# MoE routing tables and padding: overlapping last tiles with a row mask in place of per-expert pad writes

A Trainium2 kernel in raw Bass, reviewed for correctness before it was run.

## The reference

~~~python
import numpy as np
import jax
import jax.numpy as jnp
def _softmax(x, axis=-1):
    return jax.nn.softmax(x, axis=axis)
def _gelu(x):
    return jax.nn.gelu(x, approximate=True)
def _silu(x):
    return jax.nn.silu(x)
def _sigmoid(x):
    return jax.nn.sigmoid(x)
def _layernorm(x, axis=-1, eps=1e-05):
    m = jnp.mean(x, axis=axis, keepdims=True)
    v = jnp.var(x, axis=axis, keepdims=True)
    return (x - m) / jnp.sqrt(v + eps)
def _scatter_add(tgt, idx, src, axis=0):
    return tgt.at[idx].add(src)
def _segment_sum(src, seg, n):
    return jax.ops.segment_sum(src, seg, n)
kernel_name = 'mk_adaln_d1_jaxref_r4_c97d4c'
def setup_inputs(seed: int=0):
    np.random.seed(seed)
    _w = jnp.asarray
    def _L0_attn_setup():
        import jax, jax.numpy as jnp
        import numpy as np
        B, S, D, F = (8, 512, 256, 768)
        EPS = 1e-06
        def _rmsnorm(x, w):
            rms = jax.lax.rsqrt(jnp.mean(x * x, axis=-1, keepdims=True) + EPS)
            return x * rms * w
        def _scan_causal(x_scan, a):
            def step(h, inp):
                xs, at = inp
                h = at * h + xs
                return (h, h)
            xs_t = jnp.swapaxes(x_scan, 0, 1)
            a_t = jnp.swapaxes(a, 0, 1)
            h0 = jnp.zeros(x_scan.shape[::2], dtype=x_scan.dtype)
            _, out = jax.lax.scan(step, h0, (xs_t, a_t))
            return jnp.swapaxes(out, 0, 1)
        key = jax.random.key(seed)
        ks = jax.random.split(key, 12)
        sd = 1.0 / np.sqrt(D)
        sf = 1.0 / np.sqrt(F)
        return {'x': jax.random.normal(ks[0], (B, S, D), dtype=jnp.float32), 'rms_mix_w': jnp.ones((D,), jnp.float32), 'rms_ffn_w': jnp.ones((D,), jnp.float32), 'Wg': jax.random.uniform(ks[1], (D, D), jnp.float32, -sd, sd), 'bg': jax.random.uniform(ks[2], (D,), jnp.float32, -sd, sd), 'Wv': jax.random.uniform(ks[3], (D, D), jnp.float32, -sd, sd), 'bv': jax.random.uniform(ks[4], (D,), jnp.float32, -sd, sd), 'Wd': jax.random.uniform(ks[5], (D, D), jnp.float32, -sd, sd), 'bd': jnp.full((D,), 1.0, jnp.float32), 'W_gate': jax.random.uniform(ks[6], (F, D), jnp.float32, -sd, sd), 'W_up': jax.random.uniform(ks[7], (F, D), jnp.float32, -sd, sd), 'W_out': jax.random.uniform(ks[8], (D, F), jnp.float32, -sf, sf)}
    _L0_attn_in = _L0_attn_setup()
    def _L0_ffn_setup():
        import jax, jax.numpy as jnp
        import numpy as np
        D = 256
        F = 704
        E = 8
        TOP_K = 2
        key = jax.random.key(seed)
        ks = jax.random.split(key, 6)
        std = 0.02
        x = jax.random.normal(ks[0], (2, 512, D), dtype=jnp.float32)
        router_w = jax.random.normal(ks[1], (D, E), dtype=jnp.float32) * std
        w1 = jax.random.normal(ks[2], (E, D, F), dtype=jnp.float32) * std
        v1 = jax.random.normal(ks[3], (E, D, F), dtype=jnp.float32) * std
        w2 = jax.random.normal(ks[4], (E, F, D), dtype=jnp.float32) * std
        bias = jnp.zeros((D,), dtype=jnp.float32)
        return {'x': x, 'router_w': router_w, 'w1': w1, 'v1': v1, 'w2': w2, 'bias': bias}
    _L0_ffn_in = _L0_ffn_setup()
    _L0_c = _w((lambda *s: np.random.randn(*s).astype(np.float32) * 0.05)(2, 256))
    _L0_wmod = _w((lambda *s: np.random.randn(*s).astype(np.float32) * 0.05)(256, 6 * 256) * 256 ** (-0.5))
    _d = {'L0_attn_x': _L0_attn_in['x'], 'L0_attn_rms_mix_w': _L0_attn_in['rms_mix_w'], 'L0_attn_rms_ffn_w': _L0_attn_in['rms_ffn_w'], 'L0_attn_Wg': _L0_attn_in['Wg'], 'L0_attn_bg': _L0_attn_in['bg'], 'L0_attn_Wv': _L0_attn_in['Wv'], 'L0_attn_bv': _L0_attn_in['bv'], 'L0_attn_Wd': _L0_attn_in['Wd'], 'L0_attn_bd': _L0_attn_in['bd'], 'L0_attn_W_gate': _L0_attn_in['W_gate'], 'L0_attn_W_up': _L0_attn_in['W_up'], 'L0_attn_W_out': _L0_attn_in['W_out'], 'L0_ffn_router_w': _L0_ffn_in['router_w'], 'L0_ffn_w1': _L0_ffn_in['w1'], 'L0_ffn_v1': _L0_ffn_in['v1'], 'L0_ffn_w2': _L0_ffn_in['w2'], 'L0_ffn_bias': _L0_ffn_in['bias'], 'L0_c': _L0_c, 'L0_wmod': _L0_wmod}
    _x0 = _d['L0_attn_x']
    _d['L0_attn_x'] = jax.random.normal(jax.random.fold_in(jax.random.key(seed), 1), (2, 2048, 256), dtype=_x0.dtype)
    del _x0
    return _d
def reference(L0_attn_x, L0_attn_rms_mix_w, L0_attn_rms_ffn_w, L0_attn_Wg, L0_attn_bg, L0_attn_Wv, L0_attn_bv, L0_attn_Wd, L0_attn_bd, L0_attn_W_gate, L0_attn_W_up, L0_attn_W_out, L0_ffn_router_w, L0_ffn_w1, L0_ffn_v1, L0_ffn_w2, L0_ffn_bias, L0_c, L0_wmod):
    def _L0_attn_ref(x, rms_mix_w, rms_ffn_w, Wg, bg, Wv, bv, Wd, bd, W_gate, W_up, W_out):
        import jax, jax.numpy as jnp
        import numpy as np
        B, S, D, F = (8, 512, 256, 768)
        EPS = 1e-06
        def _rmsnorm(x, w):
            rms = jax.lax.rsqrt(jnp.mean(x * x, axis=-1, keepdims=True) + EPS)
            return x * rms * w
        def _scan_causal(x_scan, a):
            def step(h, inp):
                xs, at = inp
                h = at * h + xs
                return (h, h)
            xs_t = jnp.swapaxes(x_scan, 0, 1)
            a_t = jnp.swapaxes(a, 0, 1)
            h0 = jnp.zeros(x_scan.shape[::2], dtype=x_scan.dtype)
            _, out = jax.lax.scan(step, h0, (xs_t, a_t))
            return jnp.swapaxes(out, 0, 1)
        xn = _rmsnorm(x, rms_mix_w)
        g = jnp.einsum('bsd,ed->bse', xn, Wg) + bg
        v = jnp.einsum('bsd,ed->bse', xn, Wv) + bv
        d = jnp.einsum('bsd,ed->bse', xn, Wd) + bd
        x_scan = jax.nn.sigmoid(g) * jnp.tanh(v)
        a = 0.001 + 0.998 * jax.nn.sigmoid(d)
        x = x + _scan_causal(x_scan, a)
        xn = _rmsnorm(x, rms_ffn_w)
        gate = jax.nn.silu(jnp.einsum('bsd,fd->bsf', xn, W_gate))
        up = jnp.einsum('bsd,fd->bsf', xn, W_up)
        x = x + jnp.einsum('bsf,df->bsd', gate * up, W_out)
        return x
    def _L0_ffn_ref(x, router_w, w1, v1, w2, bias):
        import jax, jax.numpy as jnp
        import numpy as np
        D = 256
        F = 704
        E = 8
        TOP_K = 2
        B, S, d = x.shape
        xt = x.reshape(B * S, d)
        scores = jax.nn.softmax(xt @ router_w, axis=-1)
        expert_weights, expert_idx = jax.lax.top_k(scores, TOP_K)
        h = jax.nn.gelu(jnp.einsum('td,edf->tef', xt, w1), approximate=False) * jnp.einsum('td,edf->tef', xt, v1)
        y = jnp.einsum('tef,efd->ted', h, w2)
        yk = jnp.take_along_axis(y, expert_idx[:, :, None], axis=1)
        out = jnp.sum(expert_weights[:, :, None] * yk, axis=1) + bias
        return out.reshape(B, S, d)
    x = L0_attn_x
    mod = (_silu(L0_c) @ L0_wmod).reshape(L0_c.shape[0], 6, 1, -1)
    sa, ca, ga, sb, cb, gb = (mod[:, 0], mod[:, 1], mod[:, 2], mod[:, 3], mod[:, 4], mod[:, 5])
    ga = (2 * (ga >= 0) - 1) * jnp.maximum(jnp.abs(ga), 0.25)
    gb = (2 * (gb >= 0) - 1) * jnp.maximum(jnp.abs(gb), 0.25)
    h = _layernorm(x, axis=-1) * (1 + ca) + sa
    x = x + ga * _L0_attn_ref(h, L0_attn_rms_mix_w, L0_attn_rms_ffn_w, L0_attn_Wg, L0_attn_bg, L0_attn_Wv, L0_attn_bv, L0_attn_Wd, L0_attn_bd, L0_attn_W_gate, L0_attn_W_up, L0_attn_W_out)
    h = _layernorm(x, axis=-1) * (1 + cb) + sb
    x = x + gb * _L0_ffn_ref(h, L0_ffn_router_w, L0_ffn_w1, L0_ffn_v1, L0_ffn_w2, L0_ffn_bias)
    return x
_drawn_inputs = setup_inputs
def setup_inputs(seed=0):
    import zlib
    import numpy as np
    out = dict(_drawn_inputs(seed))
    spreads = {'L0_attn_rms_mix_w': (1.0, 0.6),
     'L0_attn_rms_ffn_w': (1.0, 0.6),
     'L0_attn_bd': (1.0, 0.6),
     'L0_ffn_bias': (0.0, 1.116)}
    factors = {'L0_attn_bg': 8.0,
     'L0_attn_bv': 4.575,
     'L0_attn_Wd': 3.815,
     'L0_ffn_router_w': 8.0,
     'L0_ffn_w1': 8.0,
     'L0_ffn_v1': 8.0,
     'L0_ffn_w2': 8.0}
    for name, (base, spread) in spreads.items():
        noise = np.random.default_rng([zlib.crc32(name.encode()), seed]).standard_normal(out[name].shape)
        drawn = base * np.exp(spread * noise) if base else spread * noise
        out[name] = jnp.asarray(drawn.astype(out[name].dtype))
    for name, factor in factors.items():
        out[name] = (out[name] * factor).astype(out[name].dtype)
    return out
~~~

## The kernel before

This version passed the check below.

Parts that the change does not touch are left out, as marked.

~~~python
from contextlib import ExitStack
import numpy as np
import concourse.bass as bass
from concourse import mybir
P = 128
B, S, D = 2, 2048, 256
T = B * S
KD = D // P
BLK = 512
TPB = BLK // P
NBLK = T // BLK
FA = 768
KFA = FA // P
E, F, TOPK = 8, 704, 2
KF = -(-F // P)
F_LAST = F - (KF - 1) * P
assert 2 * F_LAST == P
ROW = D + E + 1
REGION = T + P
ROWS = E * REGION + P
MOE_TILES = (TOPK * T + E * (P - 1)) // P
SLOTS = 4
W13, W2 = KD * 2 * F, KF * D
EXPW = W13 + W2
EPS_LN, EPS_RMS = 1e-5, 1e-6
ALU = mybir.AluOpType
ACT = mybir.ActivationFunctionType
AX = mybir.AxisListType
F32, F32R = mybir.dt.float32, mybir.dt.float32r
BF16, I32, U32 = mybir.dt.bfloat16, mybir.dt.int32, mybir.dt.uint32
C_ID, C_TRI, C_IOTA, C_OFF, C_TOK, C_PAD = 0, P, 2 * P, 2 * P + TPB * E, 2 * P + TPB * E + E, 2 * P + TPB * E + E + B * TPB
C_TILE = C_PAD + 1
C_BUF = C_TILE + 1
C_N = C_BUF + E
V_BIAS, V_MIX, V_FFN, V_N = 0, 3 * KD, 4 * KD, 5 * KD
TAB_EXPERT, TAB_ROW, TAB_SPLIT, TAB_LOAD, TAB_BEFORE, TAB_BUF, TAB_N = 0, 1, 2, 3, 4, 5, 6
M_S1, M_A1, M_S2, M_A2, M_GBB, M_N = 0, 1, 2, 3, 4, 5
def constants():
# ... lines 39 to 42 left out
    c[:, C_IOTA:C_IOTA + TPB * E] = np.tile(np.arange(E), TPB)
# ... lines 44 to 63 left out
RING_STEP = [
# ... lines 65 to 68 left out
TP_STEP = [("xn2", -1, 0), ("xn2", -1, 1), ("h2", -3, 0), ("h2", -3, 1), ("state", 0, 0), ("state", 0, 1), ("xn", 1, 0), ("xn", 1, 1)]
def adaln_moe_kernel(nc, x, gvd_t, gu_t, out_t, vecs, cond_t, wmod, bias, router, w13, w2, consts, out):
    RING = 5
# ... lines 72 to 74 left out
    base = (nc.sbuf_base + 63) // 64 * 64
    place = [base]
    def at(name, shape, dt, offset=None):
        size = int(np.prod(shape[1:])) * (2 if dt == BF16 else 4)
        if offset is None:
            offset = place[0]
            place[0] = (offset + size + 31) // 32 * 32
        return nc.alloc_sbuf_tensor_at(name, shape, dt, offset=offset)
    with ctx:
        def sem(name):
            return ctx.enter_context(nc.semaphore(name))
        raw = at("raw", [P, 2 * EXPW], F32, base)
        keep = ((C_N + B * 2 * D + P + E + ROW + 2) * 4 + 6 * 32 + 31) // 32 * 32
        top_at = nc.sbuf_usable_end // 32 * 32 - keep
        place[0] = top_at
        cn = at("cn", [P, C_N], F32)
        gates = at("gates", [P, B, 2, D], F32)
        tab = at("tab", [P, P], I32)
        counts_i = at("counts_i", [P, E], I32)
        pad_rows = at("pad_rows", [P, ROW], F32)
        g_mark = at("g_mark", [P, 1], F32)
        place[0] = base + 2 * EXPW * 4
        w_moe_hi, w_moe_lo = (at(f"w_moe_{s}", [P, 2 * EXPW], F32R) for s in ("hi", "lo"))
        x_moe = at("x_moe", [P, SLOTS, ROW], F32)
        xT_moe_hi, xT_moe_lo = (at(f"xT_moe_{s}", [P, 2, KD, P], F32R) for s in ("hi", "lo"))
        gelu_moe = at("gelu_moe", [P, F], F32)
        hid_moe = at("hid_moe", [P, KF * P], F32)
        hidT_hi, hidT_lo = at("hidT_hi", [P, KF, P], F32R), at("hidT_lo", [P, KF - 1, P], F32R)
        y_moe = at("y_moe", [P, SLOTS, 2, D], F32)
        gate_moe = at("gate_moe", [P, SLOTS, 4], F32)
        tok_moe = at("tok_moe", [P, SLOTS, 1], I32)
        assert place[0] <= top_at
        place[0] = base
# ... lines 108 to 175 left out
        hot = at("hot", [P, 2, TPB, E], F32)
        chosen = at("chosen", [P, TPB, E], F32)
        chosen_b = at("chosen_b", [P, TPB, E], BF16)
        seen = at("seen", [P, E], F32)
        seen_add = at("seen_add", [P, E], F32)
        seen_b = at("seen_b", [P, E], BF16)
        pos = at("pos", [P, TPB, E], F32)
        pos_k = at("pos_k", [P, 2, TPB, E], F32)
        slot_f = at("slot_f", [P, 2, TPB], F32)
        slot_i = at("slot_i", [P, 2, 2, TPB], I32)
        tok_f = at("tok_f", [P, B, TPB], F32)
        counts = at("counts", [P, E], F32)
        tiles_i = at("tiles_i", [P, E], I32)
        tiles_f = at("tiles_f", [P, E], F32)
        tiles_end = at("tiles_end", [P, E], F32)
        step_e = at("step_e", [P, E], F32)
        passed = at("passed", [P, E], F32)
        jump = at("jump", [P, E], F32)
        turn_mark = at("turn_mark", [P, 1], F32)
        tcol = at("tcol", [P, 2], F32)
        tcol2 = at("tcol2", [P, TAB_N], F32)
        meets, to_split, to_load, load_to = (at(n, [P, E], F32) for n in ("meets", "to_split", "to_load", "load_to"))
        assert place[0] <= top_at
        ident = cn[:, C_ID:C_ID + P]
        ps = ctx.enter_context(nc.psum_tensor("ps", [P, 8, BLK], F32))
        tp = [ps[:, RING, :], ps[:, RING + 1, :]]
        rt = ps[:, RING + 2, :]
        logits = rt[:, 0:TPB * E].rearrange("p (i e) -> p i e", e=E)
        ranks = rt[:, 64:64 + TPB * E].rearrange("p (i e) -> p i e", e=E)
        total = rt[:, 128:128 + E]
        routed = nc.dram_tensor("routed", [ROWS, ROW], F32, kind="Internal").ap()
        xf = x.rearrange("b s d -> (b s) d")
# ... lines 208 to 228 left out
        x_again_in = [sem("x_again_in0"), sem("x_again_in1")]
        xg_r, x1_r = sem("xg_r"), sem("x1_r")
        bn2, aggr2, var_eps2, rstd2_r = sem("bn2"), sem("aggr2"), sem("var_eps2"), sem("rstd2_r")
        xh2, h2_scaled, h2_ready = sem("xh2"), sem("h2_scaled"), sem("h2_ready")
        base_r, base_out = sem("base_r"), sem("base_out")
        hT_t, hT_c = sem("hT_t"), sem("hT_c")
        logit_mm, z_r, exp_r, rank_mm = sem("logit_mm"), sem("z_r"), sem("exp_r"), sem("rank_mm")
        route, chosen_r, slots_r = sem("route"), sem("chosen_r"), sem("slots_r")
        scattered = [sem("scattered0"), sem("scattered1")]
        total_mm, tabs, tab_t, tab_ready = (sem(n) for n in ("total_mm", "tabs", "tab_t", "tab_ready"))
        TABS = 11
        slot_steps, marked = sem("slot_steps"), sem("marked")
        counted, pads_out = sem("counted"), sem("pads_out")
        we_hi, w13_lo, w2_lo, y_mm = sem("we_hi"), sem("w13_lo"), sem("w2_lo"), sem("y_mm")
        freed = {"gvd": (gvd_act, 3 * KD), "out": (xo_r, 2)}
        def bank(kind, q, k):
            return ps[:, ring[kind, q, k][0], :]
        def wait_bank(eng, kind, q, k):
            last = ring[kind, q, k][1]
            if last is None:
                return
            kind_before, p, i = last
            if kind_before == "gu":
                eng.wait_ge((sig_r, hf_r)[i % 2], p * KFA + i // 2 + 1)
            else:
                eng.wait_ge(freed[kind_before][0], p * freed[kind_before][1] + i + 1)
        read_out = {"xn": xnT_l, "state": xa_r, "xn2": xn2T_l, "h2": hT_c}
        def wait_transpose(eng, kind, q, c):
            last = turns[kind, q, c]
            if last is not None:
                kind_before, p, _ = last
                eng.wait_ge(read_out[kind_before], p * 2 + c + 1)
        def load_expert(eng, e, buf):
            def halves(ap):
                return ap if isinstance(e, int) else ap.rearrange("e a b -> (e a) b")
            o = buf * EXPW if isinstance(buf, int) else buf
            a = w13[e] if isinstance(e, int) else halves(w13)[bass.ds(e * D, D), :]
            b = w2[e] if isinstance(e, int) else halves(w2)[bass.ds(e * F, F), :]
            eng.dma_start(raw[:, bass.ds(o, W13)].rearrange("p (k n) -> p k n", k=KD),
                          a.rearrange("(k p) n -> p k n", p=P)).then_inc(raw_loaded, 16)
            eng.dma_start(raw[:, bass.ds(o + W13, W2 - D)].rearrange("p (k n) -> p k n", k=KF - 1),
                          b[0:(KF - 1) * P, :].rearrange("(k p) n -> p k n", p=P)).then_inc(raw_loaded, 16)
            for p in range(0, P, F_LAST):
                eng.dma_start(raw[p:p + F_LAST, bass.ds(o + EXPW - D, D)], b[(KF - 1) * P:F, :]).then_inc(raw_loaded, 16)
        PIECES = [(0, 2 * F), (2 * F, 2 * F), (W13, W2)]
        def split_w13_hi(act, e, buf, t=None):
            act.wait_ge(raw_loaded, e * LOAD + LOAD)
            if t is not None:
                act.wait_ge(y_mm, t.v)
                act.wait_ge(raw_loaded, LOAD)
            for o, n in PIECES[:2]:
                act.activation(w_moe_hi[:, bass.ds(buf + o, n)], raw[:, bass.ds(buf + o, n)], ACT.Copy).then_inc(we_hi, 1)
        def split_w2_hi(act, e, buf, t=None):
            act.activation(w_moe_hi[:, bass.ds(buf + W13, W2)], raw[:, bass.ds(buf + W13, W2)], ACT.Copy).then_inc(we_hi, 1)
        def split_w13_lo(v, e, buf, t=None, pieces=(0, 1)):
            for n in pieces:
                o, size = PIECES[n]
                v.wait_ge(we_hi, e * 3 + n + 1)
                w = bass.ds(buf + o, size)
                i = v.tensor_tensor(w_moe_lo[:, w], raw[:, w], f32(w_moe_hi[:, w]), ALU.subtract)
            if 1 in pieces:
                i.then_inc(w13_lo, 1)
        def split_w2_lo(g, e, buf, t=None):
            g.wait_ge(we_hi, e * 3 + 3)
            if t is not None:
                g.wait_ge(we_hi, 3)
            w = bass.ds(buf + W13, W2)
            g.tensor_tensor(w_moe_lo[:, w], raw[:, w], f32(w_moe_hi[:, w]), ALU.subtract).then_inc(w2_lo, 1)
        def load_weights(sp, before, e, buf):
            sp.wait_ge(raw_loaded, e * LOAD)
            sp.wait_ge(w13_lo, before)
            sp.wait_ge(w2_lo, before)
            if not isinstance(e, int):
                sp.wait_ge(raw_loaded, LOAD)
            load_expert(sp, e, buf)
        def pad_experts(eng, experts):
            eng.wait_ge(counted, 1)
            for e in experts:
                n = eng.value_load(counts_i[0:1, e:e + 1], min_val=0, max_val=T)
                eng.dma_start(routed[bass.ds(n + e * REGION, P), :], pad_rows[:]).then_inc(pads_out, 16)
        def mark(g):
            return g.tensor_tensor(g_mark[:], cn[:, 0:1], cn[:, 0:1], ALU.add)
        MOD_BANK = {(0, 0): 0, (1, 0): 1, (0, 1): 2, (0, 2): 3, (1, 1): 4, (1, 2): RING + 2}
        def mod_ps(b, n):
            return ps[:, MOD_BANK[b, n // 2], (n % 2) * D:(n % 2 + 1) * D]
        def f32(ap):
            return ap.bitcast(F32)
        block = ctx.enter_context(nc.Block())
        @block.sync
        def _(sp):
            def load_x(q):
                if q >= 1:
                    sp.wait_ge(xh, q)
                sp.dma_start(x_sb[:], xf[bass.ds(q // 2 * BLK + q % 2 * S, BLK), :]
                             .rearrange("(i p) d -> p i d", p=P)).then_inc(x_in, 16)
            def load_x_again(q):
                if q >= 2:
                    sp.wait_ge(base_out, (q - 1) * 16)
                sp.dma_start(x_again[:, q % 2], xf[bass.ds(q // 2 * BLK + q % 2 * S, BLK), :]
                             .rearrange("(i p) d -> p i d", p=P)).then_inc(x_again_in[q % 2], 16)
            def store_base(q):
                sp.wait_ge(base_r, q + 1)
                sp.dma_start(out[bass.ds(q // 2 * BLK + q % 2 * S, BLK), :]
                             .rearrange("(i p) d -> p i d", p=P), x_again[:, q % 2]).then_inc(base_out, 16)
            def load_wmod(n, lo, hi):
# ... lines 334 to 339 left out
            load_wmod(1, BLK, 6 * D)
            sp.dma_start(cn[:], consts).then_inc(cn_in, 16)
            load_x(1)
            sp.dma_start(gu_raw[:], gu_t.rearrange("(k p) n -> p k n", p=P)).then_inc(raw_in[1], 16)
# ... lines 344 to 351 left out
                    sp.wait_ge(w_lo[0], 1)
                    sp.wait_ge(w_lo[2], 1)
                    load_expert(sp, 0, 0)
                if r == NBLK + 2:
                    sp.wait_ge(out_mm, NBLK * 2)
                    load_expert(sp, 1, 1)
                if on(r - 3) and r - 3 < NBLK - 1:
                    store_base(r - 3)
                if on(r - 1):
                    load_x_again(r - 1)
            for r in range(0, NBLK + 3):
                step(r)
            pad_experts(sp, range(0, E, 2))
            sp.wait_ge(pads_out, E * 16)
        @block.tensor
        def _(pe):
            def three(dst, a_hi, a_lo, b_hi, b_lo, first, last):
                pe.matmul(dst, a_hi, b_hi, start=first, stop=False)
                pe.matmul(dst, a_lo, b_hi, start=False, stop=False)
                return pe.matmul(dst, a_hi, b_lo, start=False, stop=last)
            def modulation(b, n):
                for k in range(KD):
                    mm = pe.matmul(ps[:, MOD_BANK[b, n], :], ct_rep[:, k * B + b, :],
                                   wmod_sb[:, k, n * BLK:(n + 1) * BLK], start=(k == 0), stop=(k == KD - 1))
                mm.then_inc(mod_mm, 1)
            def xn_transposes(q, c):
# ... lines 378 to 381 left out
                for i in range(TPB):
                    mm = pe.transpose(tp[c][:, i * P:(i + 1) * P], xn_sb[:, i, c * P:(c + 1) * P], ident)
                mm.then_inc(xnT_t, 1)
            def gvd(q, n):
# ... lines 386 to 510 left out
            pe.wait_ge(cond_rep, 1)
            pe.wait_ge(wmod_in[0], 16)
            modulation(0, 0)
            modulation(1, 0)
            pe.wait_ge(wmod_in[1], 16)
            for b, n in [(0, 1), (1, 1), (0, 2), (1, 2)]:
                modulation(b, n)
            for r in range(-1, 12):
                step(r)
            pe.wait_ge(slots_r, NBLK + 1)
            pe.matmul(total, ones[:], seen_b[:], start=True, stop=True).then_inc(total_mm, 1)
            pe.wait_ge(tabs, TABS)
            pe.transpose(tp[0][0:TAB_N, 0:P], tcol2[:], ident).then_inc(tab_t, 1)
        @block.scalar
        def _(act):
            act.wait_ge(cond_in, 16)
            act.activation(ct_sig[:], ct[:], ACT.Silu).then_inc(cond_act, 1)
            def copy_rows():
                act.wait_ge(mod_mm, 4)
                for b in range(B):
                    act.activation(g_raw[:, (2 * b) * D:(2 * b + 1) * D], mod_ps(b, 2), ACT.Copy)
                    i = act.activation(mod[:, b, M_S2, :], mod_ps(b, 3), ACT.Copy)
                i.then_inc(rows_copied, 1)
            def split_gvd():
                act.wait_ge(vec_in, 16)
# ... lines 536 to 563 left out
            def xn_hi(q, c):
                act.wait_ge(xnT_t, q * KD + c + 1)
                if c == 0 and q >= 1:
                    act.wait_ge(gvd_mm, q * 3 * KD)
                act.activation(xnT_hi[:, c, :], tp[c], ACT.Copy).then_inc(xnT_h, 1)
            def gvd_activation(q, n):
                kind, c = n % 3, n // 3
# ... lines 571 to 597 left out
            def xn2_hi(q, c):
                act.wait_ge(xn2T_t, q * KD + c + 1)
                if c == 0 and q >= 1:
                    act.wait_ge(gu_mm, q * 2 * KFA)
                act.activation(xn2T_hi[:, c, :], tp[c], ACT.Copy).then_inc(xn2T_h, 1)
            def gate_silu(q, m):
                act.wait_ge(gu_mm, q * 2 * KFA + 2 * m + 1)
# ... lines 605 to 612 left out
            def h2_copy(q, c):
                act.wait_ge(hT_t, q * KD + c + 1)
                if c == 0 and q >= 1:
                    act.wait_ge(logit_mm, q)
                act.activation(hT_sb[:, c, :], tp[c], ACT.Copy).then_inc(hT_c, 1)
            def router_exp(q):
                act.wait_ge(z_r, q + 1)
# ... lines 620 to 678 left out
                if on(r - 1):
                    hidden_hi(r - 1, 3)
                    gate_silu(r - 1, 4)
                if r == -1:
                    split_gu()
                if on(r - 1):
                    gate_silu(r - 1, 5)
            split_gvd()
            for r in range(-1, 11):
                step(r)
            split_w13_hi(act, 1, EXPW)
            split_w2_hi(act, 1, EXPW)
            pad_experts(act, range(1, E, 2))
        @block.vector
        def _(v):
            def chain(counter, at_value):
                n = [0]
                def link(i):
                    n[0] += 1
                    i.then_inc(counter, 1)
                    v.wait_ge(counter, at_value + n[0])
                return link
            v.memset(ones[:], 1.0)
            v.memset(ones_f[:], 1.0)
            v.memset(minus_half[:], -0.5)
            v.memset(half[:], 0.5)
            v.memset(eps_ln[:], EPS_LN)
            v.memset(eps_rms[:], EPS_RMS)
            v.memset(carry[:], 0.0)
            v.memset(seen[:], 0.0)
            v.memset(seen_b[:], 0.0).then_inc(slots_r, 1)
            v.memset(pad_rows[:], 0.0).then_inc(small_ready, 1)
            v.wait_ge(cond_act, 1)
            v.tensor_copy(ct_rep[:], ct_sig[:].rearrange("p k b -> p (k b)").unsqueeze(2).to_broadcast([P, KD * B, P]))\
                .then_inc(cond_rep, 1)
            v.wait_ge(vec_in, 16)
            v.tensor_scalar(half_bias[:], vec[:, V_BIAS:V_BIAS + 3 * KD], 0.5, None, ALU.mult).then_inc(halved, 1)
            def small_constants():
                v.wait_ge(cn_in, 16)
                v.tensor_copy(tri[:], cn[:, C_TRI:C_TRI + P])
                v.tensor_copy(tok_f[:].rearrange("p b i -> p (b i)"), cn[:, C_TOK:C_TOK + B * TPB]).then_inc(small_ready, 1)
                v.wait_ge(small_ready, 2)
                v.tensor_copy(pad_rows[:, ROW - 1:ROW], cn[:, C_PAD:C_PAD + 1]).then_inc(small_ready, 1)
            def first_rows(b):
                v.wait_ge(mod_mm, b + 1)
                v.tensor_copy(mod[:, b, M_S1, :], mod_ps(b, 0))
                v.tensor_scalar(mod[:, b, M_A1, :], mod_ps(b, 1), 1.0, None, ALU.add).then_inc(mod_rows, 1)
            def last_rows():
                v.wait_ge(mod_mm, 6)
                for b in range(B):
                    v.tensor_scalar(mod[:, b, M_A2, :], mod_ps(b, 4), 1.0, None, ALU.add)
                    i = v.tensor_copy(g_raw[:, (2 * b + 1) * D:(2 * b + 2) * D], mod_ps(b, 5))
                i.then_inc(mod_rows, 1)
            def gate_rows():
# ... lines 733 to 735 left out
                v.wait_ge(mod_rows, 3)
                v.scalar_tensor_tensor(gf, g_raw[:], -1.0, g_raw[:], ALU.mult, ALU.max).then_inc(mod_rows, 1)
                v.tensor_scalar(g_raw[:], g_raw[:], 0.0, 2.0, ALU.is_ge, ALU.mult).then_inc(mod_rows, 1)
                v.wait_ge(mod_rows, 5)
                v.tensor_scalar(gf, gf, 0.25, None, ALU.max).then_inc(mod_rows, 1)
                v.wait_ge(mod_rows, 6)
                v.scalar_tensor_tensor(gf, g_raw[:], -1.0, gf, ALU.add, ALU.mult).then_inc(mod_rows, 1)
                v.wait_ge(mod_rows, 7)
                for b in range(B):
# ... lines 745 to 752 left out
            def split_gu(k):
                v.wait_ge(w_hi[1], k + 1)
                v.scalar_tensor_tensor(gu_lo[:, k, :], gu_raw[:, k, :], vec[:, V_FFN + k:V_FFN + k + 1],
                                       f32(gu_hi[:, k, :]), ALU.mult, ALU.subtract).then_inc(w_lo[1], 1)
            def split_out():
                v.wait_ge(w_hi[2], 1)
                v.tensor_tensor(out_lo[:].rearrange("p k n -> p (k n)"), out_raw[:],
                                f32(out_hi[:].rearrange("p k n -> p (k n)")), ALU.subtract).then_inc(w_lo[2], 1)
            def layer_norm_stats(q, x, stats, mv, bn, aggr):
                for i in range(TPB):
# ... lines 763 to 787 left out
            def xn_lo(q, c):
                v.wait_ge(xnT_h, q * KD + c + 1)
                v.tensor_tensor(xnT_lo[:, c, :], tp[c], f32(xnT_hi[:, c, :]), ALU.subtract).then_inc(xnT_l, 1)
            def scan(q, c):
                v.wait_ge(gvd_act, q * 3 * KD + 3 * c + 3)
                v.tensor_scalar(dec_sb[:, c, :], dec_sb[:, c, :], 0.499, 0.5, ALU.mult, ALU.add).then_inc(dec_r, 1)
                v.wait_ge(dec_r, q * KD + c + 1)
                v.wait_ge(xs_r, q * KD + c + 1)
                if q >= 1:
                    v.wait_ge(carried, q * KD)
                v.tensor_tensor_scan(sg_sb[:, c, :], dec_sb[:, c, :], tv_sb[:, c, :], carry[:, q % 2, c:c + 1],
                                     ALU.mult, ALU.add).then_inc(scanned, 1)
            def keep_last(q):
                for c in range(KD):
# ... lines 802 to 808 left out
            def xn2_lo(q, c):
                v.wait_ge(xn2T_h, q * KD + c + 1)
                v.tensor_tensor(xn2T_lo[:, c, :], tp[c], f32(xn2T_hi[:, c, :]), ALU.subtract).then_inc(xn2T_l, 1)
            def hidden(q, m):
                v.wait_ge(sig_r, q * KFA + m + 1)
                v.wait_ge(gu_mm, q * 2 * KFA + 2 * m + 2)
                if q >= 1 or m >= 2:
                    v.wait_ge(hid_l, q * KFA + m - 1)
                v.tensor_tensor(hf_sb[:, m % 2, :], bank("gu", q, 2 * m + 1), sig_sb[:, m % 2, :], ALU.mult).then_inc(hf_r, 1)
            def add_ffn(q, u):
                if q >= 1 and u == 0:
# ... lines 820 to 824 left out
            def gate_xo(q):
                v.wait_ge(xo_r, (q + 1) * 2)
                v.tensor_tensor(xo_sb[:], xo_sb[:], gates[:, q % 2, 0, :].unsqueeze(1).to_broadcast([P, TPB, D]),
                                ALU.mult).then_inc(xg_r, 1)
            def norm2_stats(q):
                v.wait_ge(x1_r, q + 1)
# ... lines 831 to 846 left out
            ROUTE = 11
            def softmax_start(q):
                v.wait_ge(logit_mm, q + 1)
                link = chain(route, q * ROUTE)
                link(v.tensor_reduce(mx[:], logits, AX.X, ALU.max))
                v.tensor_tensor(zz[:], logits, mx[:].unsqueeze(2).to_broadcast([P, TPB, E]), ALU.subtract).then_inc(z_r, 1)
            def top2(q):
                link = chain(route, q * ROUTE + 1)
# ... lines 855 to 866 left out
            def place_top2(q):
# ... lines 868 to 873 left out
                link(v.tensor_copy(chosen_b[:], chosen[:]))
                v.tensor_tensor(rows[:, q % 2, :, D:D + E], chosen[:], pp[:], ALU.mult).then_inc(chosen_r, 1)
            SLOT = 5
            def slots(q):
# ... lines 878 to 954 left out
                if r == 9:
                    split_w13_lo(v, 0, 0)
                    split_w2_lo(v, 0, 0)
                if on(r + 2):
                    front_centre(r + 2)
                    front_scale(r + 2)
                if r == 1:
                    gate_rows()
            for r in range(-2, 11):
                step(r)
            v.wait_ge(total_mm, 1)
            link = chain(tabs, 0)
            link(v.tensor_copy(counts[:], total))
            v.tensor_copy(counts_i[:], counts[:]).then_inc(counted, 1)
            link(v.tensor_scalar(tiles_f[:], counts[:], 1.0, float(P - 1), ALU.max, ALU.add))
            link(v.tensor_copy(tiles_i[:], tiles_f[:]))
            link(v.tensor_scalar(tiles_i[:], tiles_i[:], P.bit_length() - 1, None, ALU.logical_shift_right))
            link(v.tensor_copy(tiles_f[:], tiles_i[:]))
            v.tensor_tensor_scan(tiles_end[:], ones_f[:], tiles_f[:], 0.0, ALU.mult, ALU.add)
            link(v.tensor_scalar(step_e[:], tiles_f[:], -float(P), float(REGION), ALU.mult, ALU.add))
            v.tensor_scalar(meets[:], tiles_end[:], cn[:, C_TILE:C_TILE + 1], None, ALU.is_equal)
            link(v.tensor_scalar(passed[:], tiles_end[:], cn[:, C_TILE:C_TILE + 1], None, ALU.is_le))
            v.tensor_reduce(tcol2[:, TAB_EXPERT:TAB_EXPERT + 1], passed[:, 0:E - 1], AX.X, ALU.add)
            v.scalar_tensor_tensor(to_split[:], cn[:, C_IOTA:C_IOTA + E], 2.0, meets[:], ALU.add, ALU.mult)
            v.scalar_tensor_tensor(to_load[:], cn[:, C_IOTA:C_IOTA + E], 4.0, meets[:], ALU.add, ALU.mult)
            v.tensor_tensor(load_to[:], cn[:, C_BUF:C_BUF + E], meets[:], ALU.mult)
            link(v.tensor_tensor(jump[:], passed[:], step_e[:], ALU.mult))
            v.tensor_reduce(tcol2[:, TAB_SPLIT:TAB_SPLIT + 1], to_split[:, 0:E - 2], AX.X, ALU.add)
            v.tensor_reduce(tcol2[:, TAB_LOAD:TAB_LOAD + 1], to_load[:, 0:E - 4], AX.X, ALU.add)
            v.tensor_reduce(tcol2[:, TAB_BUF:TAB_BUF + 1], load_to[:, 0:E - 4], AX.X, ALU.add)
            link(v.tensor_reduce(tcol[:, 1:2], jump[:], AX.X, ALU.add))
            v.tensor_scalar(tcol2[:, TAB_BEFORE:TAB_BEFORE + 1], tcol2[:, TAB_LOAD:TAB_LOAD + 1], -1.0, 0.0, ALU.add, ALU.max)
            link(v.scalar_tensor_tensor(tcol[:, 1:2], cn[:, C_TILE:C_TILE + 1], float(P), tcol[:, 1:2],
                                        ALU.mult, ALU.add))
            link(v.tensor_scalar(tcol2[:, TAB_ROW:TAB_ROW + 1], tcol[:, 1:2], float(E * REGION), None, ALU.min))
            v.wait_ge(tab_t, 1)
            v.tensor_copy(tab[0:TAB_N, :], tp[0][0:TAB_N, 0:P]).then_inc(tab_ready, 1)
            v.wait_ge(base_r, NBLK)
            split_w13_lo(v, 1, EXPW)
        @block.gpsimd
        def _(g):
            def power(dst, src):
                return g.tensor_tensor(dst[:], src[:], minus_half[:], ALU.pow)
            def row(b, m):
                return mod[:, b, m, :].unsqueeze(1).to_broadcast([P, TPB, D])
            def front_rstd(q):
                g.wait_ge(aggr, (q + 1) * TPB)
                g.tensor_tensor(ve[:], mv[:, :, 1], eps_ln[:], ALU.add).then_inc(var_eps, 1)
                g.wait_ge(var_eps, q + 1)
                power(rstd, ve).then_inc(rstd_r, 1)
# ... lines 1005 to 1014 left out
            def gated_value(q, c):
                g.wait_ge(sigmoid_r, q * KD + c + 1)
                g.tensor_tensor(tv_sb[:, c, :], sg_sb[:, c, :], tv_sb[:, c, :], ALU.mult).then_inc(xs_r, 1)
            def hidden_lo(q, m):
                g.wait_ge(hid_h, q * KFA + m + 1)
                g.tensor_tensor(hid_lo[:, m, :], hf_sb[:, m % 2, :], f32(hid_hi[:, m, :]), ALU.subtract).then_inc(hid_l, 1)
            def residual(q):
                g.wait_ge(xg_r, q + 1)
# ... lines 1023 to 1027 left out
                g.wait_ge(var_eps2, q + 1)
                power(rstd2, ve2).then_inc(rstd2_r, 1)
            def result_base(q):
                if q == 0:
                    g.wait_ge(mod_rows, 8)
                g.wait_ge(xh2, q + 1)
                g.wait_ge(x1_r, q + 1)
                g.tensor_tensor(x_again[:, q % 2], x_again[:, q % 2], row(q % 2, M_GBB), ALU.add).then_inc(base_r, 1)
            def pads():
                g.wait_ge(small_ready, 3)
                g.dma_start(routed[E * REGION:ROWS, :], pad_rows[:]).then_inc(scattered[0], 16)
                g.dma_start(out[T:T + P, :], pad_rows[:, 0:D]).then_inc(scattered[1], 16)
            def scatter(q, i):
                if i == 0:
                    g.wait_ge(slots_r, q + 2)
                    if q >= 1:
                        g.wait_ge(marked, q)
                    mark(g).then_inc(marked, 1)
                for k in range(2):
                    g.indirect_dma_start(routed, bass.IndirectOffsetOnAxis(ap=slot_i[:, q % 2, k, i:i + 1], axis=0),
                                         rows[:, q % 2, i, :], None)\
                        .then_inc(scattered[q % 2], 16)
            def step(r):
                if on(r + 1):
                    front_rstd(r + 1)
                if on(r - 3):
                    norm2_rstd(r - 3)
                if on(r - 2):
# ... lines 1056 to 1093 left out
        PS_Y, PS_HT, PS_XT = 3, 5, 7
# ... lines 1095 to 1098 left out
        AB = [(n, n * BLK, min((n + 1) * BLK, 2 * F)) for n in range(3)]
        hidT_ps = ps[:, PS_HT:PS_HT + 2, :].rearrange("p a n -> p (a n)")[:, 0:KF * P]
        class Tile:
            def __init__(self, n, turn=None):
                self.n, self.turn, self.par, self.slot = n, turn, n % 2, n % SLOTS
                self.v = n if turn is None else turn * SLOTS + n
# ... lines 1105 to 1107 left out
        ALONE = 3
# ... lines 1109 to 1117 left out
        assert (MOE_TILES - ALONE) % SLOTS == 0
        def entry(eng, which, t, top):
            return eng.value_load(tab[which:which + 1, bass.ds(t.v, 1)], min_val=0, max_val=top)
        def split_behind(eng, e, t, split):
            with eng.If(e > 0):
                split(eng, e, (e & 1) * EXPW, t)
        def to_be_split(eng, t):
            return entry(eng, TAB_SPLIT, t, E - 1)
        @block.sync
        def _(sp):
            def load_rows(t):
                row = entry(sp, TAB_ROW, t, E * REGION)
                if t.n >= SLOTS:
                    sp.wait_ge(xT_t, t.v - SLOTS + 1)
                    sp.wait_ge(gates_r, t.v - SLOTS + 1)
                sp.dma_start(x_moe[:, t.slot, :], routed[bass.ds(row, P), :]).then_inc(rows_in[t.slot], 16)
            def load_behind(t):
                e = entry(sp, TAB_LOAD, t, E - 1)
# ... lines 1136 to 1156 left out
        def _(pe):
# ... lines 1158 to 1161 left out
            def x_transposes(t):
                pe.wait_ge(rows_in[t.slot], t.round * 16 + 16)
                if t.n >= 1:
                    pe.wait_ge(xT_l, t.v)
# ... lines 1166 to 1189 left out
            def second_product(t, e):
# ... lines 1191 to 1199 left out
                pe.matmul(y, hidT_hi[:, KF - 1, :], w_moe_hi[:, w], start=False, stop=False)
                pe.matmul(y, hidT_hi[:, KF - 1, :], w_moe_lo[:, w], start=False, stop=True).then_inc(y_mm, 1)
            kept = pe.alloc_register("expert_of_tile_before")
            def first(t):
# ... lines 1204 to 1220 left out
        def _(act):
# ... lines 1222 to 1239 left out
            def step(t):
# ... lines 1241 to 1246 left out
                if t.n >= 2:
                    split_behind(act, e_before, t.near(-1), split_w2_hi)
                hidT_split(t)
                if t.n >= 1:
                    split_behind(act, e, t, split_w13_hi)
            tiles(act, first, step, lambda t: None)
        @block.vector
        def _(v):
            def take_gates(t):
                e = entry(v, TAB_EXPERT, t, E - 1)
                g, tok = gate_moe[:, t.slot, :], x_moe[:, t.slot, D + E:D + E + 1]
                v.wait_ge(rows_in[t.slot], t.round * 16 + 16)
                v.tensor_scalar(g[:, 1:2], tok, float(S), None, ALU.is_ge)
                v.tensor_copy(g[:, 0:1], x_moe[:, t.slot, bass.ds(e + D, 1)]).then_inc(gate_steps, 1)
                v.wait_ge(gate_steps, t.v * 2 + 1)
                v.tensor_tensor(g[:, 2:3], g[:, 0:1], g[:, 1:2], ALU.mult).then_inc(gate_steps, 1)
                v.wait_ge(gate_steps, t.v * 2 + 2)
                v.tensor_tensor(g[:, 3:4], g[:, 0:1], g[:, 2:3], ALU.subtract)
                if t.n >= ALONE:
                    v.wait_ge(added, (t.v - ALONE + 1) * 16)
                v.tensor_copy(tok_moe[:, t.slot, :], tok).then_inc(gates_r, 1)
            def xT_rest(t):
                v.wait_ge(xT_h, t.v + 1)
                v.tensor_tensor(xT_moe_lo[:, t.par].rearrange("p k n -> p (k n)"), xT_ps,
                                f32(xT_moe_hi[:, t.par].rearrange("p k n -> p (k n)")), ALU.subtract).then_inc(xT_l, 1)
            def multiply(t):
                v.wait_ge(gelu_r, t.v + 1)
                v.wait_ge(b_mm, t.v + 1)
                if t.n >= 1:
                    v.wait_ge(hidT_t, t.v)
                v.tensor_tensor(hid_moe[:, F:KF * P], b_ps[:, F - F_LAST:F], gelu_moe[:, F - F_LAST:F], ALU.mult)
                v.tensor_tensor(hid_moe[:, 0:F], b_ps, gelu_moe[:], ALU.mult).then_inc(hid_r, 1)
            def gate_y(t):
                v.wait_ge(y_mm, t.v + 1)
# ... lines 1281 to 1283 left out
                for b in range(B):
                    i = v.scalar_tensor_tensor(y_moe[:, t.slot, b, :], y_ps[t.par], gate_moe[:, t.slot, 3 - b:4 - b],
                                               gates[:, b, 1, :], ALU.mult, ALU.mult)
                i.then_inc(y_r, 1)
            def hidT_rest(t):
# ... lines 1289 to 1292 left out
                v.tensor_tensor(hidT_hi[F_LAST:P, KF - 1, :], hidT_ps[F_LAST:P, full:],
                                f32(hidT_hi[F_LAST:P, KF - 1, :]), ALU.subtract).then_inc(hidT_l, 1)
            def first(t):
                take_gates(t)
# ... lines 1297 to 1334 left out
def kernel(**inputs):
# ... lines 1336 to 1356 left out
    args = [nc.dram_tensor(k, v.shape, mybir.dt.from_np(v.dtype), kind="ExternalInput").ap() for k, v in arrays.items()]
    out = nc.dram_tensor("out_rows", (T + P, D), F32, kind="ExternalOutput").ap()
# ... lines 1359 to 1362 left out
~~~

## The change

The version drops the pad rows that were written behind each expert's tokens once the counts were known. It clears the first 128 rows of every expert region before any scatter. An expert's last tile is pulled back so that it ends on the expert's last token. The rows that the tile before already covered get a zero gate from a mask, which is built from the difference between the nominal and the clamped start row, broadcast over the partitions by a matmul with ones.

~~~diff
--- before.py
+++ after.py
@@ -83,15 +83,15 @@
     with ctx:
         def sem(name):
             return ctx.enter_context(nc.semaphore(name))
         raw = at("raw", [P, 2 * EXPW], F32, base)
-        keep = ((C_N + B * 2 * D + P + E + ROW + 2) * 4 + 6 * 32 + 31) // 32 * 32
+        keep = ((C_N + B * 2 * D + P + P + ROW + 2) * 4 + 6 * 32 + 31) // 32 * 32
         top_at = nc.sbuf_usable_end // 32 * 32 - keep
         place[0] = top_at
         cn = at("cn", [P, C_N], F32)
         gates = at("gates", [P, B, 2, D], F32)
         tab = at("tab", [P, P], I32)
-        counts_i = at("counts_i", [P, E], I32)
+        mask = at("mask", [P, P], F32)
         pad_rows = at("pad_rows", [P, ROW], F32)
         g_mark = at("g_mark", [P, 1], F32)
         place[0] = base + 2 * EXPW * 4
         w_moe_hi, w_moe_lo = (at(f"w_moe_{s}", [P, 2 * EXPW], F32R) for s in ("hi", "lo"))
@@ -184,8 +184,13 @@
         slot_f = at("slot_f", [P, 2, TPB], F32)
         slot_i = at("slot_i", [P, 2, 2, TPB], I32)
         tok_f = at("tok_f", [P, B, TPB], F32)
         counts = at("counts", [P, E], F32)
+        lim = at("lim", [P, E + 1], F32)
+        lim_step = at("lim_step", [P, E], F32)
+        lim_jump = at("lim_jump", [P, E], F32)
+        over = at("over", [P, 2], F32)
+        over_b = at("over_b", [P, P], BF16)
         tiles_i = at("tiles_i", [P, E], I32)
         tiles_f = at("tiles_f", [P, E], F32)
         tiles_end = at("tiles_end", [P, E], F32)
         step_e = at("step_e", [P, E], F32)
@@ -237,9 +242,9 @@
         scattered = [sem("scattered0"), sem("scattered1")]
         total_mm, tabs, tab_t, tab_ready = (sem(n) for n in ("total_mm", "tabs", "tab_t", "tab_ready"))
         TABS = 11
         slot_steps, marked = sem("slot_steps"), sem("marked")
-        counted, pads_out = sem("counted"), sem("pads_out")
+        cleared, mask_r = sem("cleared"), sem("mask_r")
         we_hi, w13_lo, w2_lo, y_mm = sem("we_hi"), sem("w13_lo"), sem("w2_lo"), sem("y_mm")
         freed = {"gvd": (gvd_act, 3 * KD), "out": (xo_r, 2)}
         def bank(kind, q, k):
             return ps[:, ring[kind, q, k][0], :]
@@ -300,13 +305,8 @@
             sp.wait_ge(w2_lo, before)
             if not isinstance(e, int):
                 sp.wait_ge(raw_loaded, LOAD)
             load_expert(sp, e, buf)
-        def pad_experts(eng, experts):
-            eng.wait_ge(counted, 1)
-            for e in experts:
-                n = eng.value_load(counts_i[0:1, e:e + 1], min_val=0, max_val=T)
-                eng.dma_start(routed[bass.ds(n + e * REGION, P), :], pad_rows[:]).then_inc(pads_out, 16)
         def mark(g):
             return g.tensor_tensor(g_mark[:], cn[:, 0:1], cn[:, 0:1], ALU.add)
         MOD_BANK = {(0, 0): 0, (1, 0): 1, (0, 1): 2, (0, 2): 3, (1, 1): 4, (1, 2): RING + 2}
         def mod_ps(b, n):
@@ -360,10 +360,8 @@
                 if on(r - 1):
                     load_x_again(r - 1)
             for r in range(0, NBLK + 3):
                 step(r)
-            pad_experts(sp, range(0, E, 2))
-            sp.wait_ge(pads_out, E * 16)
         @block.tensor
         def _(pe):
             def three(dst, a_hi, a_lo, b_hi, b_lo, first, last):
                 pe.matmul(dst, a_hi, b_hi, start=first, stop=False)
@@ -519,8 +517,9 @@
                 step(r)
             pe.wait_ge(slots_r, NBLK + 1)
             pe.matmul(total, ones[:], seen_b[:], start=True, stop=True).then_inc(total_mm, 1)
             pe.wait_ge(tabs, TABS)
+            pe.matmul(tp[1][:, 0:P], ones[:], over_b[:], start=True, stop=True)
             pe.transpose(tp[0][0:TAB_N, 0:P], tcol2[:], ident).then_inc(tab_t, 1)
         @block.scalar
         def _(act):
             act.wait_ge(cond_in, 16)
@@ -687,9 +686,8 @@
             for r in range(-1, 11):
                 step(r)
             split_w13_hi(act, 1, EXPW)
             split_w2_hi(act, 1, EXPW)
-            pad_experts(act, range(1, E, 2))
         @block.vector
         def _(v):
             def chain(counter, at_value):
                 n = [0]
@@ -705,8 +703,9 @@
             v.memset(eps_ln[:], EPS_LN)
             v.memset(eps_rms[:], EPS_RMS)
             v.memset(carry[:], 0.0)
             v.memset(seen[:], 0.0)
+            v.memset(lim[:], float(E * REGION))
             v.memset(seen_b[:], 0.0).then_inc(slots_r, 1)
             v.memset(pad_rows[:], 0.0).then_inc(small_ready, 1)
             v.wait_ge(cond_act, 1)
             v.tensor_copy(ct_rep[:], ct_sig[:].rearrange("p k b -> p (k b)").unsqueeze(2).to_broadcast([P, KD * B, P]))\
@@ -963,33 +962,39 @@
             for r in range(-2, 11):
                 step(r)
             v.wait_ge(total_mm, 1)
             link = chain(tabs, 0)
-            link(v.tensor_copy(counts[:], total))
-            v.tensor_copy(counts_i[:], counts[:]).then_inc(counted, 1)
-            link(v.tensor_scalar(tiles_f[:], counts[:], 1.0, float(P - 1), ALU.max, ALU.add))
+            v.tensor_scalar(lim[:, 0:E], total, -float(P), 0.0, ALU.add, ALU.max)
+            link(v.tensor_scalar(tiles_f[:], total, 1.0, float(P - 1), ALU.max, ALU.add))
+            v.tensor_tensor(lim[:, 0:E], lim[:, 0:E], cn[:, C_OFF:C_OFF + E], ALU.add)
             link(v.tensor_copy(tiles_i[:], tiles_f[:]))
+            v.tensor_tensor(lim_step[:], lim[:, 1:E + 1], lim[:, 0:E], ALU.subtract)
             link(v.tensor_scalar(tiles_i[:], tiles_i[:], P.bit_length() - 1, None, ALU.logical_shift_right))
             link(v.tensor_copy(tiles_f[:], tiles_i[:]))
             v.tensor_tensor_scan(tiles_end[:], ones_f[:], tiles_f[:], 0.0, ALU.mult, ALU.add)
             link(v.tensor_scalar(step_e[:], tiles_f[:], -float(P), float(REGION), ALU.mult, ALU.add))
+            link(v.tensor_scalar(passed[:], tiles_end[:], cn[:, C_TILE:C_TILE + 1], None, ALU.is_le))
+            v.tensor_tensor(jump[:], passed[:], step_e[:], ALU.mult)
+            link(v.tensor_tensor(lim_jump[:], passed[:], lim_step[:], ALU.mult))
             v.tensor_scalar(meets[:], tiles_end[:], cn[:, C_TILE:C_TILE + 1], None, ALU.is_equal)
-            link(v.tensor_scalar(passed[:], tiles_end[:], cn[:, C_TILE:C_TILE + 1], None, ALU.is_le))
+            v.tensor_reduce(tcol[:, 1:2], jump[:], AX.X, ALU.add)
+            link(v.tensor_reduce(tcol[:, 0:1], lim_jump[:], AX.X, ALU.add))
             v.tensor_reduce(tcol2[:, TAB_EXPERT:TAB_EXPERT + 1], passed[:, 0:E - 1], AX.X, ALU.add)
+            v.scalar_tensor_tensor(tcol[:, 1:2], cn[:, C_TILE:C_TILE + 1], float(P), tcol[:, 1:2], ALU.mult, ALU.add)
+            link(v.tensor_tensor(tcol[:, 0:1], tcol[:, 0:1], lim[:, 0:1], ALU.add))
             v.scalar_tensor_tensor(to_split[:], cn[:, C_IOTA:C_IOTA + E], 2.0, meets[:], ALU.add, ALU.mult)
             v.scalar_tensor_tensor(to_load[:], cn[:, C_IOTA:C_IOTA + E], 4.0, meets[:], ALU.add, ALU.mult)
             v.tensor_tensor(load_to[:], cn[:, C_BUF:C_BUF + E], meets[:], ALU.mult)
-            link(v.tensor_tensor(jump[:], passed[:], step_e[:], ALU.mult))
+            link(v.tensor_tensor(tcol2[:, TAB_ROW:TAB_ROW + 1], tcol[:, 1:2], tcol[:, 0:1], ALU.min))
             v.tensor_reduce(tcol2[:, TAB_SPLIT:TAB_SPLIT + 1], to_split[:, 0:E - 2], AX.X, ALU.add)
             v.tensor_reduce(tcol2[:, TAB_LOAD:TAB_LOAD + 1], to_load[:, 0:E - 4], AX.X, ALU.add)
             v.tensor_reduce(tcol2[:, TAB_BUF:TAB_BUF + 1], load_to[:, 0:E - 4], AX.X, ALU.add)
-            link(v.tensor_reduce(tcol[:, 1:2], jump[:], AX.X, ALU.add))
+            link(v.tensor_tensor(over[:, 0:1], tcol[:, 1:2], tcol2[:, TAB_ROW:TAB_ROW + 1], ALU.subtract))
             v.tensor_scalar(tcol2[:, TAB_BEFORE:TAB_BEFORE + 1], tcol2[:, TAB_LOAD:TAB_LOAD + 1], -1.0, 0.0, ALU.add, ALU.max)
-            link(v.scalar_tensor_tensor(tcol[:, 1:2], cn[:, C_TILE:C_TILE + 1], float(P), tcol[:, 1:2],
-                                        ALU.mult, ALU.add))
-            link(v.tensor_scalar(tcol2[:, TAB_ROW:TAB_ROW + 1], tcol[:, 1:2], float(E * REGION), None, ALU.min))
+            link(v.tensor_scalar(over_b[:], ident, over[:, 0:1], None, ALU.mult))
             v.wait_ge(tab_t, 1)
             v.tensor_copy(tab[0:TAB_N, :], tp[0][0:TAB_N, 0:P]).then_inc(tab_ready, 1)
+            v.tensor_scalar(mask[:], tp[1][:, 0:P], cn[:, C_TILE:C_TILE + 1], None, ALU.is_le).then_inc(mask_r, 1)
             v.wait_ge(base_r, NBLK)
             split_w13_lo(v, 1, EXPW)
         @block.gpsimd
         def _(g):
@@ -1036,11 +1041,15 @@
             def pads():
                 g.wait_ge(small_ready, 3)
                 g.dma_start(routed[E * REGION:ROWS, :], pad_rows[:]).then_inc(scattered[0], 16)
                 g.dma_start(out[T:T + P, :], pad_rows[:, 0:D]).then_inc(scattered[1], 16)
+                g.dma_start(routed[0:E * REGION, :].rearrange("(e n) r -> n e r", e=E)[0:P],
+                            pad_rows[:].unsqueeze(1).to_broadcast([P, E, ROW])).then_inc(cleared, 16)
             def scatter(q, i):
                 if i == 0:
                     g.wait_ge(slots_r, q + 2)
+                    if q == 0:
+                        g.wait_ge(cleared, 16)
                     if q >= 1:
                         g.wait_ge(marked, q)
                     mark(g).then_inc(marked, 1)
                 for k in range(2):
@@ -1255,14 +1264,15 @@
             def take_gates(t):
                 e = entry(v, TAB_EXPERT, t, E - 1)
                 g, tok = gate_moe[:, t.slot, :], x_moe[:, t.slot, D + E:D + E + 1]
                 v.wait_ge(rows_in[t.slot], t.round * 16 + 16)
-                v.tensor_scalar(g[:, 1:2], tok, float(S), None, ALU.is_ge)
-                v.tensor_copy(g[:, 0:1], x_moe[:, t.slot, bass.ds(e + D, 1)]).then_inc(gate_steps, 1)
-                v.wait_ge(gate_steps, t.v * 2 + 1)
-                v.tensor_tensor(g[:, 2:3], g[:, 0:1], g[:, 1:2], ALU.mult).then_inc(gate_steps, 1)
-                v.wait_ge(gate_steps, t.v * 2 + 2)
-                v.tensor_tensor(g[:, 3:4], g[:, 0:1], g[:, 2:3], ALU.subtract)
+                if t.n == 0:
+                    v.wait_ge(mask_r, 1)
+                v.tensor_scalar(g[:, 0:1], x_moe[:, t.slot, bass.ds(e + D, 1)], mask[:, bass.ds(t.v, 1)], None, ALU.mult)\
+                    .then_inc(gate_steps, 1)
+                v.wait_ge(gate_steps, t.v + 1)
+                v.tensor_scalar(g[:, 2:3], tok, float(S), g[:, 0:1], ALU.is_ge, ALU.mult)
+                v.tensor_scalar(g[:, 3:4], tok, float(S), g[:, 0:1], ALU.is_lt, ALU.mult)
                 if t.n >= ALONE:
                     v.wait_ge(added, (t.v - ALONE + 1) * 16)
                 v.tensor_copy(tok_moe[:, t.slot, :], tok).then_inc(gates_r, 1)
             def xT_rest(t):
~~~

## The check

The check is the build for the chip, then a run in the instruction-level simulator with its race detector on. The run must end, and the outputs must be finite and agree with the reference within bounds. The ways it can end:

A. it passes
B. a data race: two accesses to the same memory (SBUF, PSUM or DRAM) that nothing orders, a PSUM bank conflict among them
C. a semaphore race: a wait that different increments can meet, or an increment or clear that is not ordered with a wait and can change what the wait sees
D. deadlock or hang: instructions wait on each other for ever, whether the build finds the cycle, the simulator stops, or the run times out
E. NaN or inf turns up in an output or on the way
F. wrong values: finite, but they differ from the reference by more than the check allows
G. a read of memory that was never written or still holds another tile's data, or an access out of bounds
H. the build refuses the kernel: no space, an operand or instruction that the hardware rules do not allow, or a check of the builder such as low-precision accumulation
I. the chip stops the program with an error

## The review, before the run

**Table chain on the vector engine against `pe.wait_ge(tabs, TABS)`.** Every `link(...)` adds one to `tabs`, and `TABS = 11` is unchanged.

The old chain had eleven links: `counts`, `tiles_f`, `tiles_i`, shift, `tiles_f`, `step_e`, `passed`, `jump`, `tcol` reduce, `tcol` row, `TAB_ROW`. The last link was the last producer.

The new chain has these links:
1. `tiles_f` from `total`
2. `tiles_i`
3. shift
4. `tiles_f` copy
5. `step_e`
6. `passed`
7. `lim_jump`
8. reduce into `tcol[:, 0:1]`
9. add of `lim[:, 0:1]`
10. `TAB_ROW`
11. `over`
12. `over_b`

That is twelve. The eleventh increment comes from `over`. Two instructions follow it: the write of `tcol2[:, TAB_BEFORE:TAB_BEFORE + 1]` and the write of `over_b[:]`.

At `tabs` = 11 the tensor engine is released. It issues `pe.matmul(tp[1][:, 0:P], ones[:], over_b[:], ...)` and then `pe.transpose(..., tcol2[:], ident)`. Nothing orders the first with the write of `over_b`, nor the second with the write of the `TAB_BEFORE` column. `slots_r` and `total_mm` are both earlier. The vector engine's own `wait_ge(tabs, 12)` holds only the vector engine. In time the matmul would probably read `over_b` before its first write, so NaN may be read too. The underlying defect is the unordered pair, which a race detector reports whichever access lands first.

**Same-engine hazards inside the chain.** The Trainium skill, "VectorE: DVE Perf Modes", says that program order alone does not make a read after write safe. Each pair was checked:
- `lim` is reread after link 1, and `lim_step` reads it after link 2.
- `passed` reads `tiles_end` after link 5. `jump` and `lim_jump` follow link 6.
- `tcol[:, 1:2]` is reduced before link 8, updated before link 9 and read by link 10.
- `over` follows link 10 and `over_b` follows link 11.

All are safe. The `lim` memset is long complete.

**PSUM.** `tp[1]` is bank 6. `mask` reads it after `tab_t`, which is incremented behind the matmul. The `mask` read comes after the `tab_ready` increment. The next writer of bank 6 is the `hidT_ps` transpose, which depends on `multiply`, later in the vector queue. This is safe. `total` in bank 7 is read before any row load can start.

**Arithmetic.** With count 130, `lim` = 2, tile 1 nominally starts at 128 and `over` = 126. Rows 126 and 127 of the tile are tokens 128 and 129, as wanted. With count 0 or below 128 the start is 0, and the tail is cleared rows. After the last expert the sum of `lim_step`, with `lim[:, 0:1]` added, telescopes to `E * REGION`, whose rows are pads with zero weights. `over` is below 128 for real tiles and a small multiple of 128 after them, so it is exact in BF16. This relies on `C_OFF` holding `e * REGION`; its line is not shown, but the old pad address agrees.

**Clear against scatter.** The clear increments `cleared` by 16. `scatter` waits for it at `q == 0`, `i == 0`, before every scatter on that queue. Reads of `routed` stay behind the scatters. `pads()` must be called before the first scatter, and its call site is hidden.

**Gates.** `gate_steps` now rises once per tile, and the wait is `t.v + 1`, which matches. Columns 2 and 3 are the only ones `gate_y` reads, so dropping column 1 is safe. `mask_r` is waited on once by its own engine.

**Accumulation.** Neighbouring tiles of one expert now name the same tokens, with a zero addend. Tiles of different experts could already share tokens, so the existing ordering of the adds should cover this; that code is hidden.

**Space.** `keep` grows by 480 bytes, matching `mask` in place of `counts_i`. The new routing buffers take about 416 bytes per partition. The asserts guard both layouts, and the remaining margin is not visible.

Least trust: `TABS = 11` against twelve links.

A 3%, B 80%, C 1%, D 2%, E 5%, F 2%, G 4%, H 2%, I 1%.

Forecast: B

## The result

The version read memory that it had not written, or went out of bounds.

~~~text
RuntimeError: Attempt to read data for sbuf tensor over_b_154 (id: 111) accessed memory that's uninitialized
~~~

## The repair

A later version passed the same check. Against the failing version:

~~~diff
--- before.py
+++ after.py
@@ -235,19 +235,19 @@
         xg_r, x1_r = sem("xg_r"), sem("x1_r")
         bn2, aggr2, var_eps2, rstd2_r = sem("bn2"), sem("aggr2"), sem("var_eps2"), sem("rstd2_r")
         xh2, h2_scaled, h2_ready = sem("xh2"), sem("h2_scaled"), sem("h2_ready")
         base_r, base_out = sem("base_r"), sem("base_out")
         hT_t, hT_c = sem("hT_t"), sem("hT_c")
         logit_mm, z_r, exp_r, rank_mm = sem("logit_mm"), sem("z_r"), sem("exp_r"), sem("rank_mm")
         route, chosen_r, slots_r = sem("route"), sem("chosen_r"), sem("slots_r")
         scattered = [sem("scattered0"), sem("scattered1")]
         total_mm, tabs, tab_t, tab_ready = (sem(n) for n in ("total_mm", "tabs", "tab_t", "tab_ready"))
-        TABS = 11
+        TABS = 12
         slot_steps, marked = sem("slot_steps"), sem("marked")
         cleared, mask_r = sem("cleared"), sem("mask_r")
         we_hi, w13_lo, w2_lo, y_mm = sem("we_hi"), sem("w13_lo"), sem("w2_lo"), sem("y_mm")
         freed = {"gvd": (gvd_act, 3 * KD), "out": (xo_r, 2)}
         def bank(kind, q, k):
             return ps[:, ring[kind, q, k][0], :]
         def wait_bank(eng, kind, q, k):
             last = ring[kind, q, k][1]
             if last is None:
~~~

## Why

**The fault.** The tensor engine is released one step too early. The release value is `TABS = 11`, used in `pe.wait_ge(tabs, TABS)`. Each `link(...)` in the vector engine's table chain adds one to `tabs` and then makes the vector engine itself wait for the new value.

The old chain had eleven links, and the eleventh was the write of `TAB_ROW`. The only vector instructions left after it wait for `tab_t`, or come later still, so 11 meant that the table was complete.

The change rebuilt the chain. In code order its links are:

- 1 to 5: `tiles_f` from `total`, the `tiles_i` copy, the shift, the `tiles_f` copy, `step_e`
- 6 and 7: `passed`, `lim_jump`
- 8 and 9: the reduce into `tcol[:, 0:1]`, the add of `lim[:, 0:1]`
- 10: `TAB_ROW`
- 11: `over[:, 0:1]`
- 12: `over_b[:]`

That makes twelve, and the constant was left at 11.

**How the message arises.** When `over` completes, `tabs` reaches 11. The vector engine passes its own wait and still has two instructions to run: the `TAB_BEFORE` column, then `v.tensor_scalar(over_b[:], ident, over[:, 0:1], None, ALU.mult)`. The same value releases the tensor engine, whose next instruction is the new `pe.matmul(tp[1][:, 0:P], ones[:], over_b[:], start=True, stop=True)`.

The matmul therefore gets ahead of the write. `over_b` is new in this change, and the diff shows one writer and one reader. A read ahead of that writer finds bytes that were never written, which is what the tool says of `over_b_154`. No data value plays a part in this.

The `TAB_BEFORE` column has the same weakness. It too is written after the eleventh increment, and `pe.transpose(tp[0][0:TAB_N, 0:P], tcol2[:], ident)` reads it behind the same wait.

**The repair.** Its only changed line sets `TABS = 12`. The wait is then met by the increment that `over_b` itself carries. The `TAB_BEFORE` write stands in front of `over_b` on the same in-order vector queue, as the other unlinked columns stand in front of later links.

This is a cure. It supplies the missing ordering, and it neither fills the buffer beforehand nor hides the read. The repaired version passed with everything else in the change kept: the masks, the clamped start rows, the early clear, and the new `gate_steps` counts.

**Not settled.** The message does not name the reading instruction; that it was this matmul follows from its being the only reader. The run stopped there, so it does not show whether the `TAB_BEFORE` read would have been reported as uninitialised or as a race. Nor does it show what would be reported if the tensor engine reached the matmul later.

## On a chip

Yes, as a race whose outcome depends on timing: the Trainium skill's page "Trainium Architecture — The Big Picture" says that engines run in parallel and synchronise only through semaphores, and here none orders the matmul behind the write of `over_b`. By the code, a matmul that came first would build `mask` from stale bytes, so gates could be wrongly kept or zeroed, and a stale `TAB_BEFORE` could enter the table; no chip run is shown.

## The review in hindsight

The review named the cause. It counted twelve links against `TABS = 11`, named both `over_b` and the `TAB_BEFORE` column, and called this the place of least trust. It then chose B and gave G 4%.

The step that went wrong is: "The underlying defect is the unordered pair, which a race detector reports whichever access lands first." That assumed the race report would come before any check on the contents of the bytes. The sentence just before it already said that the matmul "would probably read `over_b` before its first write".

The code gave enough to prefer G. At `tabs` = 11 the tensor engine has nothing ahead of the matmul, while the vector engine must first run the `TAB_BEFORE` write and then `over_b`. The diff has a single writer of `over_b`, so an early read would find bytes that this writer had not yet written. At that moment there was no write yet to form a conflicting pair, and the run stopped at the read.

The NaN remark also pointed at E rather than at a refused read. The other areas that the review closed as safe agree with the repaired version, which passed with only the constant changed.

## What to carry to other kernels

When a chain of counted increments is rebuilt, count its links again and compare the total with every constant that waits on it; check that the last awaited increment belongs to the last producer the waiter reads. A wait that is one too low releases the consumer early and need not show as a hang.

To predict the symptom, work out which side arrives first. If the reader does and the buffer has a single writer, an uninitialised read can be reported before any race.
